# A change to a kernel

A Trainium2 kernel in raw Bass. Each change is traced through the code before it is run; then its result is given, and at the end why.

## The inputs

From the reference program:

~~~python
kernel_name = 'mk_metaformer_d4_conv_nhwc128_r4_2532b5'
~~~

The reference program's inputs, by name, type and shape:

~~~text
x: float32 [1, 128, 128, 32]
L0_conv_ln_in_w: float32 [32]
L0_conv_ln_in_b: float32 [32]
L0_conv_Wga: float32 [32, 32]
L0_conv_bga: float32 [32]
L0_conv_Wla: float32 [32, 32]
L0_conv_bla: float32 [32]
L0_conv_Wgb: float32 [32, 32]
L0_conv_bgb: float32 [32]
L0_conv_Wlb: float32 [32, 32]
L0_conv_blb: float32 [32]
L0_conv_ln_o_w: float32 [32]
L0_conv_ln_o_b: float32 [32]
L0_conv_Wgo: float32 [32, 32]
L0_conv_bgo: float32 [32]
L0_conv_Wlo: float32 [32, 32]
L0_conv_blo: float32 [32]
L0_ffn_gate_w: float32 [16, 32]
L0_ffn_gate_b: float32 [16]
L0_ffn_weight1: float32 [16, 33, 128]
L0_ffn_weight2: float32 [16, 129, 32]
L1_conv_mask: float32 [1, 128, 128]
L1_conv_w_ap: float32 [32, 32]
L1_conv_b_ap: float32 [32]
L1_conv_w_ag: float32 [32, 32]
L1_conv_b_ag: float32 [32]
L1_conv_w_bp: float32 [32, 32]
L1_conv_b_bp: float32 [32]
L1_conv_w_bg: float32 [32, 32]
L1_conv_b_bg: float32 [32]
L1_conv_w_g: float32 [32, 32]
L1_conv_b_g: float32 [32]
L1_conv_w_z: float32 [32, 32]
L1_conv_b_z: float32 [32]
L1_conv_ln_in_w: float32 [32]
L1_conv_ln_in_b: float32 [32]
L1_conv_ln_out_w: float32 [32]
L1_conv_ln_out_b: float32 [32]
L1_ffn_W: float32 [32, 32]
L1_ffn_V: float32 [32, 32]
L1_ffn_gamma: float32 [32]
L1_ffn_beta: float32 [32]
L2_conv_W: float32 [9, 32, 32]
L2_ffn_W: float32 [32, 32]
L2_ffn_V: float32 [32, 32]
L2_ffn_gamma: float32 [32]
L2_ffn_beta: float32 [32]
L3_conv_norm_g: float32 [32]
L3_conv_norm_b: float32 [32]
L3_conv_w1: float32 [32, 64]
L3_conv_b1: float32 [64]
L3_conv_w2: float32 [32, 64]
L3_conv_b2: float32 [64]
L3_conv_wg: float32 [32, 32]
L3_conv_bg: float32 [32]
L3_conv_onorm_g: float32 [32]
L3_conv_onorm_b: float32 [32]
L3_conv_wo: float32 [32, 32]
L3_conv_bo: float32 [32]
L3_ffn_router_w: float32 [32, 8]
L3_ffn_router_b: float32 [8]
L3_ffn_expert_w: float32 [8, 32, 32]
L3_ffn_expert_b: float32 [8, 32]
~~~

## The kernel

This version passes the check below. Parts that the changes do not touch are left out, as marked.

~~~python
from contextlib import ExitStack
import concourse.bass as bass
from concourse import mybir
from concourse.alu_op_type import AluOpType as ALU
F32 = mybir.dt.float32
I32 = mybir.dt.int32
BF16 = mybir.dt.bfloat16
ACT = mybir.ActivationFunctionType
AX = mybir.AxisListType
N = 128
C = 32
G, S = 4, 32
NC = N * C
GC = G * C
BANK = 512
Q = 8
LAG = 2
LOADS = 4
SQ = S // Q
E0, K0, H0 = 16, 8, 128
SEG = N // E0
SEGI = N // SEG
SEGT = SEGI * N
E3 = 8
SLOTS = 4
HALF_ROWS = G * C // 2
TAPS = 9
CHUNK = 16
WARM = 12
ROUNDS = ((CHUNK - WARM, WARM, 0), (0, CHUNK, WARM))
STEPS = WARM + CHUNK
STREAMS = 2
NCH = NC // CHUNK
NS = NCH // STREAMS
NCH_N = N // CHUNK
NS_N = NCH_N // STREAMS
STREAM_ORDER = ((0, 1), (1, 0))
ROWCH = N // CHUNK
ROWS_S = ROWCH // STREAMS
GENERAL_ROUNDS = G * NCH - 1
GENERAL_SCANS = ROWCH - 1
EPS, EPS_C = 1e-5, 1e-6
TRIS = ("L0", "L1", "L3")
# ... lines 44 to 50 stand in the diff
SCAN_TOL = 2.0 * FIXED_TOL
PAR = {}
_at = 0
for _name, _count in (
    [(f"{l}_w", 160) for l in ("L0", "L1", "L3")] + [(f"{l}_wo", 32) for l in ("L0", "L1", "L3")]
    + [(f"{l}_{v}", 1) for l in ("L0", "L1", "L3") for v in ("lnw", "lnb", "low", "lob")]
    + [("gate", E0), ("gate_b", 1), ("conv", TAPS * C)]
    + [(f"{l}_{v}", n) for l in ("R1", "R2") for v, n in (("W", C), ("VT", C), ("gamma", 1), ("beta", 1))]
    + [("router", E3), ("expert", E3 * C)]
):
    PAR[_name] = (_at, _count)
    _at += _count
NPAR = _at
ROW = {}
_at = 0
for _name, _count in ([(f"{l}_b", 160) for l in ("L0", "L1", "L3")] + [(f"{l}_bo", 32) for l in ("L0", "L1", "L3")]
                      + [("router_b", E3), ("expert_b", E3 * C)]):
    ROW[_name] = (_at, _count)
    _at += _count
NROW = _at
class Stage:
    def __init__(self, name, src, dst, scratch, eps, e2):
        self.name, self.s, self.at = name, {}, {}
        self.src, self.dst, self.scratch = src, dst, scratch
        self.eps, self.e2 = eps, e2
        self.ready = None
        self.function = None
        self.banks_free = []
        self.outputs_of = None
        self.wbank = self.wcol = 0
def build(nc, x_d, par_d, row_d, mask_d, w1_d, w2_d, w2l_d, out_d):
    with ExitStack() as ctx:
        def sb(name, shape, dt=F32):
            return ctx.enter_context(nc.sbuf_tensor(name, shape, dt))
        def sem(name):
            return ctx.enter_context(nc.semaphore(name))
        XR = sb("x_rows", [N, NC])
        XC = sb("x_cols", [N, NC])
        Z = sb("z", [N, NC])
        SQR = sb("squares", [N, NC])
        ZT = sb("z_t", [GC, S, N])
        AB = sb("ab", [N, 2 * NC])
        BT = ZT
        GATE = sb("gate", [N, NC])
        SIG = sb("sig", [N, SLOTS, 2 * GC])
        TMP = sb("tmp", [N, 2, 2 * BANK])
        par = sb("par", [GC, NPAR])
        row = sb("row", [1, NROW])
        mask = sb("mask", [N, N])
        stats = sb("stats", [N, 4, N])
        moments = sb("moments", [N, Q, SQ * G, 3])
        ident = sb("ident", [N, N])
        d32 = sb("d32", [N, C])
        d16 = sb("d16", [N, E0])
        e16 = sb("e16", [E0, SEG, E0])
        m4 = sb("m4", [N, G])
        m2 = sb("m2", [N, 2])
        m8 = sb("m8", [N, SEG])
        cent = sb("cent", [GC, GC])
        same32 = sb("same32", [N, G, C])
        same16 = sb("same16", [N, SEG, E0])
        shift = sb("shift", [N, N])
        eps = sb("eps", [N, 4])
        onesf = sb("onesf", [1, N])
        warm_out = sb("warm_out", [1, 32])
        wp = {l: sb(f"wp_{l}", [GC, 2, 5 * C]) for l in TRIS}
        wo = {l: sb(f"wo_{l}", [GC, 2, GC]) for l in TRIS}
        bo = {l: sb(f"bo_{l}", [N, C]) for l in TRIS}
        scaled = {l: sb(f"scaled_{l}", [GC, 5 * C]) for l in TRIS}
        wotmp = {l: sb(f"wotmp_{l}", [GC, GC + C]) for l in TRIS}
        lnb_at = {l: sb(f"lnb_at_{l}", [C, GC]) for l in TRIS}
        last = sb("last", [C, G, C])
        gate_cent = sb("gate_cent", [GC, E0])
        fold = sb("fold", [GC, GC])
        gw = sb("gw", [GC, 2, N])
        PSUM = ctx.enter_context(nc.psum_tensor("psum", [N, 8 * BANK], F32))
        def bank(b, cols=BANK, n=1):
            return PSUM[:, b * BANK:b * BANK + (n - 1) * BANK + cols]
# ... lines 129 to 139 left out
        par_in = sem("par_in")
# ... lines 141 to 177 left out
        f0 = stage("F0", "scale turn", "w_gate w_dve lg_ps lg_act pad best top neg cand_ps cand fin mk_ps mk sel exp esum tot_ps tot w wt_ps"
                   " wt_act wt_dve pool_ps pl plt_ps plt h_ps h o_ps outm_ps outm y_ps done", src=XC, eps=1, e2=0.0)
# ... lines 180 to 192 left out
        f0.ready = x_chunks(t0)
        t1.ready = [[(f0.s["done"], min(2 * (q % 4) + 2 + SEGI * (q // 4), SEGI // 2))] for q in range(Q)]
# ... lines 195 to 201 left out
        for L in (t0, t1, t3, f3):
            L.function = ACT.Sigmoid
        f0.function = ACT.Exp
        f0.outputs_of, r1.outputs_of = t0, t1
# ... lines 206 to 212 left out
        def over_c(t):
            return t.unsqueeze(3).to_broadcast([N, SQ, G, C])
# ... lines 215 to 219 left out
        def ln_dve_step(dve, L, u):
# ... lines 221 to 232 left out
            if 0 <= before < Q:
# ... lines 234 to 239 left out
                dve.tensor_tensor(Z4[:, r, :, 0:c], X4[:, r, :, 0:c],
                                  ln_moment(before, 1).unsqueeze(3).to_broadcast([N, SQ, G, c]), ALU.subtract)\
# ... lines 242 to 260 left out
        def ln_pool_step(pool, L, u):
            q = u - 1
            if 0 <= q < Q:
# ... lines 264 to 273 left out
                pool.tensor_tensor(Z4[:, r, :, 0:c], values[:, r, :, 0:c],
                                   RSTD[:, q].unsqueeze(3).to_broadcast([N, SQ, G, c]), ALU.mult).then_inc(L.s["z"], 1)
# ... lines 276 to 293 left out
        def turn_pe(pe, L, b, src, ps="zt_ps", act="zt_act", dve="zt_dve"):
            if b >= 2:
                pe.wait_ge(L.s[dve if b % 2 else act], L.at[dve if b % 2 else act] + b // 2)
            for k in range(4):
                m = pe.transpose(bank(b % 2)[:, k * N:(k + 1) * N], src(4 * b + k), ident[:, :])
            m.then_inc(L.s[ps], 1)
        def turn_copy(eng, L, b, dst, done, ps="zt_ps"):
# ... lines 301 to 312 left out
        def turn_z_pe(pe, L, b):
# ... lines 314 to 318 left out
            for k in range(4):
                m = pe.transpose(bank(b % 2)[:, k * N:(k + 1) * N], block_of(Z)(4 * b + k), ident[:, :])
# ... lines 321 to 324 left out
        def consts_pool(pool):
            pool.memset(ident[:, :], 0.0).then_inc(const_pool, 1)
            pool.wait_ge(const_pool, 1)
            pool.affine_select(out=ident[:, :], in_=ident[:, :], compare_op=ALU.not_equal, fill=1.0, base=0,
# ... lines 329 to 339 left out
        def consts_dve(dve):
            dve.wait_ge(const_pool, POOL_CONSTS)
            i3 = ident[:, :]
            dve.tensor_reduce(d32[:, :], i3.rearrange("p (g c) -> p c g", g=G), AX.X, ALU.add).then_inc(const_dve, 1)
            dve.tensor_reduce(m4[:, :], i3.rearrange("p (g c) -> p g c", g=G), AX.X, ALU.add).then_inc(const_dve, 1)
            dve.tensor_reduce(d16[:, :], i3.rearrange("p (s e) -> p e s", e=E0), AX.X, ALU.add).then_inc(const_dve, 1)
            dve.tensor_reduce(m8[:, :], i3.rearrange("p (s e) -> p s e", e=E0), AX.X, ALU.add).then_inc(const_dve, 1)
            dve.wait_ge(const_dve, 4)
            g_c = [N, G, C]
            dve.tensor_scalar(cent[:, :].rearrange("p (g c) -> p g c", g=G), m4[:, :].unsqueeze(2).to_broadcast(g_c),
                              -1.0 / C, None, ALU.mult).then_inc(const_dve, 1)
            dve.wait_ge(const_dve, 5)
            dve.tensor_tensor(cent[:, :], cent[:, :], ident[:, :], ALU.add).then_inc(const_dve, 1)
            dve.tensor_scalar(same32[:, :, :], d32[:, :].unsqueeze(1).to_broadcast(g_c), 1.0 / G, None, ALU.mult)\
                .then_inc(const_dve, 1)
            dve.tensor_copy(same16[:, :, :], d16[:, :].unsqueeze(1).to_broadcast([N, SEG, E0])).then_inc(const_dve, 1)
            dve.tensor_copy(e16[:, :, :], d16[0:E0, :].unsqueeze(1).to_broadcast([E0, SEG, E0])).then_inc(const_dve, 1)
            dve.tensor_scalar(fold[:, :].rearrange("p (g c) -> p g c", g=G), m4[:, :].unsqueeze(2).to_broadcast(g_c),
                              d32[:, C - 1:C], -1.0, ALU.mult, ALU.mult).then_inc(const_dve, 1)
            dve.wait_ge(const_dve, 10)
            dve.tensor_tensor(fold[:, :], fold[:, :], ident[:, :], ALU.add).then_inc(const_dve, 1)
            dve.tensor_tensor(m2[:, :], m4[:, 0:2], m4[:, 2:4], ALU.add).then_inc(const_dve, 1)
# ... lines 362 to 366 left out
        def by_groups(w, k):
            shape = [GC, k, G, C]
            return w.rearrange("p (k c) -> p k c", k=k).unsqueeze(2).to_broadcast(shape), \
                m4[:, :].unsqueeze(1).unsqueeze(3).to_broadcast(shape)
        TRI_W = 4
        def tri_weights1_dve(dve, L):
# ... lines 373 to 378 left out
            dve.tensor_tensor(wotmp[l][:, 0:GC].rearrange("p (g c) -> p g c", g=G),
                              wotmp[l][:, GC:].unsqueeze(1).to_broadcast([GC, G, C]),
                              m4[:, :].unsqueeze(2).to_broadcast([GC, G, C]), ALU.mult).then_inc(sm, 1)
        def tri_weights2_dve(dve, L):
# ... lines 383 to 385 left out
            dve.tensor_tensor(wp[l][:, :, :], bank(L.wbank)[:, 0:5 * C].unsqueeze(1).to_broadcast([GC, 2, 5 * C]),
                              m2[:, :].unsqueeze(2).to_broadcast([GC, 2, 5 * C]), ALU.mult).then_inc(sm, 1)
# ... lines 388 to 390 left out
            if L is t0:
                dve.tensor_copy(gate_cent[:, :], bank(L.wbank)[:, 320:320 + E0]).then_inc(f0.s["w_gate"], 1)
        def tri_weights_pe(pe, L):
# ... lines 394 to 396 left out
            pe.matmul(bank(L.wbank)[:, 160:192], pcol(f"{l}_lob", C).to_broadcast([C, N]), pcol(f"{l}_wo", C),
# ... lines 398 to 400 left out
            if L is t0:
                pe.matmul(bank(L.wbank)[:, 320:320 + E0], cent[:, :], pcol("gate"), start=True, stop=True)
# ... lines 403 to 412 left out
        def tri_pe(pe, L):
# ... lines 414 to 462 left out
            for b in range(S // 4):
                if b >= 2:
                    pe.wait_ge(L.s["kt"], L.at["kt"] + b - 1)
                for k in range(4):
                    m = pe.transpose(bank(b % 2)[:, k * N:(k + 1) * N], block_of(Z)(4 * b + k), ident[:, :])
# ... lines 468 to 517 left out
        def gate_bias(eng, L, b):
            cols = slice(b * BANK, (b + 1) * BANK)
            eng.wait_ge(L.s["gate"], L.at["gate"] + 4 * b + 4)
            eng.tensor_tensor(L.scratch[:, cols].rearrange("p (n c) -> p n c", c=C),
                              GATE[:, cols].rearrange("p (n c) -> p n c", c=C),
                              bo[L.name][:, :].unsqueeze(1).to_broadcast([N, 16, C]), ALU.mult)\
# ... lines 524 to 562 left out
                                  SQR[:, b * BANK:(b + 1) * BANK].rearrange("p (n c) -> p n c", c=C), AX.X, ALU.add)\
                    .then_inc(L.s["o_sum"], 1)
            def out_inverse(b):
                dve.wait_ge(L.s["o_std"], L.at["o_std"] + b + 1)
                dve.reciprocal(stats[:, 3, 16 * b:16 * b + 16], stats[:, 0, 16 * b:16 * b + 16]).then_inc(L.s["o_rstd"], 1)
            def out_gate(b):
                dve.wait_ge(L.s["o_rg"], L.at["o_rg"] + b + 1)
                if b >= 2:
                    dve.wait_ge(L.s["done"], L.at["done"] + b - 1)
                dve.tensor_tensor(TMP[:, b % 2, 0:BANK].rearrange("p (s h f) -> p h s f", s=4, h=2),
                                  o_bank(b)[:, :, :, 0, :],
                                  GATE[:, b * BANK:(b + 1) * BANK].rearrange("p (s h f) -> p h s f", s=4, h=2), ALU.mult)\
                    .then_inc(L.s["o_mul"], 1)
            for t in range(TRI_LN + LN_STEPS if after else S // 4 + 4):
                if 4 <= t < S // 4 + 4:
                    out_gate(t - 4)
                if 3 <= t < S // 4 + 3:
                    out_inverse(t - 3)
                if 2 <= t < S // 4 + 2:
                    out_sum(t - 2)
                if after:
                    ln_dve_step(dve, after, t - TRI_LN)
        def tri_pool(pool, L, after):
            X4 = blocks(L.src)
            XB = L.scratch
            pool.wait_ge(L.s["w_dve"], L.at["w_dve"] + TRI_W)
            for b in range(S // 4):
                gate_bias(pool, L, b)
                add_x(pool, L, b)
            pool.wait_ge(L.s["xb"], L.at["xb"] + S // 4)
            for t in range(TRI_LN + LN_STEPS if after else S // 4 + 4):
                b = t - 3
                if 0 <= b < S // 4:
                    pool.wait_ge(L.s["o_rstd"], L.at["o_rstd"] + b + 1)
                    g = GATE[:, b * BANK:(b + 1) * BANK].rearrange("p (n c) -> p n c", c=C)
                    pool.tensor_tensor(g, g, stats[:, 3, 16 * b:16 * b + 16].unsqueeze(2).to_broadcast([N, 16, C]),
                                       ALU.mult).then_inc(L.s["o_rg"], 1)
                b = t - 4
                if 0 <= b < S // 4:
                    pool.wait_ge(L.s["o_mul"], L.at["o_mul"] + b + 1)
                    pool.tensor_tensor(X4[:, :, 4 * b:4 * b + 4, :].rearrange("p g s c -> p s g c"),
                                       XB[:, b * BANK:(b + 1) * BANK].rearrange("p (s g c) -> p s g c", s=4, g=G),
                                       TMP[:, b % 2, 0:BANK].rearrange("p (s g c) -> p s g c", s=4, g=G), ALU.add)\
                        .then_inc(L.s["done"], 1)
                if after:
                    ln_pool_step(pool, after, t - TRI_LN)
        def turn_x_pe(pe, V):
            src = V.src[:, :].rearrange("p (n c) -> p c n", c=C)
            wait_all(pe, V.ready)
            for b in range(C // 4):
                if b >= 4:
                    pe.wait_ge(V.s["dve" if b % 2 else "act"], V.at["dve" if b % 2 else "act"] + b // 2 - 1)
                for k in range(4):
                    m = pe.transpose(bank(b % 4)[:, k * N:(k + 1) * N], src[:, 4 * b + k, :], ident[:, :])
                m.then_inc(V.s["ps"], 1)
        def turn_x_copy(eng, V, odd):
            dst = V.dst[:, :].rearrange("p (n c) -> p c n", c=C)
            for b in range(odd, C // 4, 2):
                eng.wait_ge(V.s["ps"], V.at["ps"] + b + 1)
                src = bank(b % 4).rearrange("p (c n) -> p c n", c=4)
                if odd:
                    eng.tensor_copy(dst[:, 4 * b:4 * b + 4, :], src).then_inc(V.s["dve"], 1)
                else:
                    eng.activation(dst[:, 4 * b:4 * b + 4, :], src, ACT.Copy).then_inc(V.s["act"], 1)
        LOG = AB[:, 0:SEGT + K0]
        REPL = AB[:, SEGT + K0:2 * (SEGT + K0)]
        PROB = SQR[:, 0:SEGT]
        WGT = SQR[:, SEGT:2 * SEGT]
        WT = GATE[:, 0:SEGI * N].rearrange("p (i f) -> p i f", i=SEGI)
        PM = TMP[:, 0, 0:SEG * C].rearrange("p (s c) -> p s c", s=SEG)
        best = sb("best", [N, 4 * K0])
        top = sb("top", [N, 6, K0])
# ... lines 635 to 644 stand in the diff
            v = gw[:, :, :].rearrange("p q (b r e) -> p q b r e", b=G, r=2)
            dve.wait_ge(f0.s["w_gate"], f0.at["w_gate"] + 1)
            for q in range(2):
                dve.tensor_tensor(v[:, q, :, q, :], gate_cent[:, :].unsqueeze(1).to_broadcast([GC, G, E0]),
                                  m4[:, :].unsqueeze(2).to_broadcast([GC, G, E0]), ALU.mult).then_inc(f0.s["w_dve"], 1)
        def f0_pe(pe):
            L = f0
            pe.wait_ge(L.s["w_dve"], L.at["w_dve"] + 2)
            for b in range(-1, S // 4):
                if b + 1 < S // 4:
                    turn_z_pe(pe, L, b + 1)
                if b >= 0:
                    q, r = b // 4, b % 4
                    wait_output_read(pe, L, b)
                    pe.wait_ge(L.s["zt"], L.at["zt"] + b + 1)
                    m = pe.matmul(bank(AS_FREED[r]), gw[:, q, :], ZT[:, 4 * b:4 * b + 4, :], start=(q == 0), stop=(q == 1))
                    if q == 1:
                        m.then_inc(L.s["lg_ps"], 1)
            tri_weights_pe(pe, t1)
            pe.wait_ge(L.s["top"], L.at["top"] + 1)
            for s in range(SEG):
                m = pe.matmul(bank(6)[0:E0, s * K0:(s + 1) * K0], ident[:, s * E0:(s + 1) * E0], top[:, 0, :],
                              start=True, stop=True)
            m.then_inc(L.s["cand_ps"], 1)
            pe.wait_ge(L.s["fin"], L.at["fin"] + 4)
            pe.matmul(bank(7)[:, 0:SEG * K0 + 1], e16[:, :, :], cand[:, 3, :], start=True, stop=True)\
                .then_inc(L.s["mk_ps"], 1)
            pe.wait_ge(L.s["lg_act"], L.at["lg_act"] + 4)
            later_weights_pe(pe)
            zi = Z[:, :].rearrange("p (r i g c) -> p i g r c", r=2, i=SEGI, g=G)
            def pool_rows(b):
                name = "wt_dve" if b % 2 else "wt_act"
                pe.wait_ge(L.s[name], L.at[name] + b // 2 + 1)
                for i in range(4 * b, 4 * b + 4):
                    m = pe.matmul(bank(7)[:, 128:128 + SEG * C], WT[:, i, :], zi[:, i], start=(i == 0), stop=(i == SEGI - 1))
                return m
            for b in range(SEGI // 4):
                pe.wait_ge(L.s["w"], L.at["w"] + b + 1)
                if b >= 2:
                    pe.wait_ge(L.s["wt_dve" if b % 2 else "wt_act"], L.at["wt_dve" if b % 2 else "wt_act"] + b // 2)
                for k in range(4):
                    i = 4 * b + k
                    m = pe.transpose(bank(2 + b % 2)[:, k * N:(k + 1) * N], WGT[:, i * N:(i + 1) * N], ident[:, :])
                m.then_inc(L.s["wt_ps"], 1)
                if b == 1:
                    pe.wait_ge(L.s["esum"], L.at["esum"] + 1)
                    pe.matmul(bank(6)[:, 256:257], same16[:, :, :], small[:, 4:5], start=True, stop=True)\
                        .then_inc(L.s["tot_ps"], 1)
                if b >= 1:
# ... lines 694 to 709 stand in the diff
            pe.wait_ge(L.s["outm"], L.at["outm"] + 1)
            for V, count in ((t1, TRI_W), (t3, TRI_W), (f3, 2), (r1, 1), (r2, 1)):
                pe.wait_ge(V.s["w_dve"], V.at["w_dve"] + count)
            for b in range(SEGI // 2):
                if b >= 4:
                    pe.wait_ge(L.s["done"], L.at["done"] + b - 3)
                for k in range(2):
                    i = 2 * b + k
                    m = pe.matmul(bank(2 + b % 4)[:, k * SEG * C:(k + 1) * SEG * C], WGT[:, i * N:(i + 1) * N],
                                  outm[:, :, :], start=True, stop=True)
                m.then_inc(L.s["y_ps"], 1)
        def f0_act(act):
            L = f0
            for b in range(4):
                act.wait_ge(L.s["lg_ps"], L.at["lg_ps"] + b + 1)
                act.activation(LOG[:, b * BANK:(b + 1) * BANK], bank(AS_FREED[b]), ACT.Identity, bias=pcol("gate_b"))\
                    .then_inc(L.s["lg_act"], 1)
            act.wait_ge(L.s["neg"], L.at["neg"] + 1)
            act.activation(PROB, LOG[:, 0:SEGT], ACT.Exp, bias=small[:, 0:1], accum_out=small[:, 1:2])\
                .then_inc(L.s["exp"], 1)
            act.wait_ge(L.s["mk"], L.at["mk"] + 2)
            act.activation(small[:, 3:4], small[:, 6:7], ACT.Exp, bias=top[:, 0, 0:1], scale=-1.0)\
                .then_inc(L.s["exp"], 1)
            warm_table(act, ACT.Gelu)
            for b in range(0, SEGI // 4, 2):
# ... lines 735 to 746 stand in the diff
                dve.wait_ge(L.s["lg_act"], L.at["lg_act"] + b + 1)
                dve.max(best[:, b * K0:(b + 1) * K0], LOG[:, b * BANK:(b + 1) * BANK]).then_inc(L.s["best"], 1)
            dve.wait_ge(L.s["best"], L.at["best"] + 4)
# ... lines 750 to 756 stand in the diff
            dve.wait_ge(L.s["cand"], L.at["cand"] + 1)
            dve.max(cand[:, 1, 0:K0], cand[:, 0, 0:nk]).then_inc(L.s["fin"], 1)
            dve.wait_ge(L.s["fin"], L.at["fin"] + 1)
            dve.match_replace(out=cand[:, 2, 0:nk], in_to_replace=cand[:, 1, 0:K0], in_values=cand[:, 0, 0:nk],
                              imm_value=-3.0 * FAR).then_inc(L.s["fin"], 1)
            dve.wait_ge(L.s["fin"], L.at["fin"] + 2)
            dve.tensor_tensor(cand[:, 3, 0:nk], cand[:, 2, 0:nk], cand[:, 0, 0:nk], ALU.not_equal).then_inc(L.s["fin"], 1)
            dve.tensor_copy(cand[:, 3, nk:nk + 1], cand[:, 1, 0:1]).then_inc(L.s["fin"], 1)
            dve.wait_ge(L.s["mk_ps"], L.at["mk_ps"] + 1)
            seg = TMP[:, 1, 0:nk].rearrange("p (s k) -> p s k", s=SEG)
            dve.tensor_tensor(seg, bank(7, nk).rearrange("p (s k) -> p s k", s=SEG),
                              m8[:, :].unsqueeze(2).to_broadcast([N, SEG, K0]), ALU.mult).then_inc(L.s["mk"], 1)
            dve.tensor_copy(small[:, 6:7], bank(7)[:, nk:nk + 1]).then_inc(L.s["mk"], 1)
            dve.wait_ge(L.s["mk"], L.at["mk"] + 1)
            dve.tensor_reduce(top[:, 1, :], seg.rearrange("p s k -> p k s"), AX.X, ALU.add).then_inc(L.s["sel"], 1)
            dve.wait_ge(L.s["sel"], L.at["sel"] + 1)
            dve.tensor_tensor(top[:, 2, :], top[:, 1, :], top[:, 0, :], ALU.mult).then_inc(L.s["sel"], 1)
            dve.tensor_scalar(top[:, 3, :], top[:, 1, :], -1.0, FAR, ALU.add, ALU.mult).then_inc(L.s["sel"], 1)
            dve.wait_ge(L.s["sel"], L.at["sel"] + 3)
            dve.tensor_tensor(top[:, 4, :], top[:, 2, :], top[:, 3, :], ALU.add).then_inc(L.s["sel"], 1)
            dve.wait_ge(L.s["sel"], L.at["sel"] + 4)
            dve.match_replace(out=REPL, in_to_replace=top[:, 4, :], in_values=LOG, imm_value=-3.0 * FAR)\
                .then_inc(L.s["sel"], 1)
            dve.wait_ge(L.s["sel"], L.at["sel"] + 5)
            dve.wait_ge(L.s["exp"], L.at["exp"] + 1)
            for b in range(SEGI // 4):
                cols = slice(b * BANK, (b + 1) * BANK)
                dve.scalar_tensor_tensor(out=WGT[:, cols], in0=REPL[:, cols], scalar=-2.0 * FAR, in1=PROB[:, cols],
                                         op0=ALU.is_lt, op1=ALU.mult).then_inc(L.s["w"], 1)
            dve.wait_ge(L.s["exp"], L.at["exp"] + 2)
            dve.tensor_tensor(small[:, 4:5], small[:, 1:2], small[:, 3:4], ALU.mult).then_inc(L.s["esum"], 1)
            for b in range(1, SEGI // 4, 2):
                dve.wait_ge(L.s["wt_ps"], L.at["wt_ps"] + b + 1)
                dve.tensor_copy(WT[:, 4 * b:4 * b + 4, :], bank(2 + b % 2)).then_inc(L.s["wt_dve"], 1)
                if b == 1:
                    dve.wait_ge(L.s["tot_ps"], L.at["tot_ps"] + 1)
                    dve.reciprocal(small[:, 2:3], bank(6)[:, 256:257]).then_inc(L.s["tot"], 1)
                    dve.wait_ge(L.s["tot"], L.at["tot"] + 1)
                    dve.tensor_tensor(small[:, 5:6], small[:, 2:3], small[:, 3:4], ALU.mult).then_inc(L.s["tot"], 1)
                    later_weights_dve(dve)
            dve.wait_ge(L.s["pool_ps"], L.at["pool_ps"] + 1)
            own = m8[:, :].unsqueeze(2).to_broadcast([N, SEG, C])
            dve.wait_ge(L.s["tot"], L.at["tot"] + 2)
            dve.scalar_tensor_tensor(out=PM, in0=bank(7)[:, 128:128 + SEG * C].rearrange("p (s c) -> p s c", s=SEG),
                                     scalar=small[:, 5:6], in1=own, op0=ALU.mult, op1=ALU.mult)\
                .then_inc(L.s["pl"], 1)
            dve.wait_ge(L.s["pl"], L.at["pl"] + 1)
            dve.tensor_reduce(pool32[:, :], PM.rearrange("p s c -> p c s"), AX.X, ALU.add).then_inc(L.s["pl"], 1)
# ... lines 805 to 814 stand in the diff
            dve.wait_ge(L.s["outm_ps"], L.at["outm_ps"] + 1)
            dve.scalar_tensor_tensor(out=outm[:, :, :], in0=bank(6)[:, 352:352 + C].unsqueeze(1).to_broadcast([N, SEG, C]),
                                     scalar=small[:, 5:6], in1=own, op0=ALU.mult, op1=ALU.mult)\
                .then_inc(L.s["outm"], 1)
            xi = XC[:, :].rearrange("p (s i c) -> p i s c", s=SEG, i=SEGI)
            for b in range(SEGI // 2):
                dve.wait_ge(L.s["y_ps"], L.at["y_ps"] + b + 1)
                for k in range(2):
                    x = xi[:, 2 * b + k]
                    i = dve.tensor_tensor(x, x, bank(2 + b % 4)[:, k * SEG * C:(k + 1) * SEG * C]
                                          .rearrange("p (s c) -> p s c", s=SEG), ALU.add)
                i.then_inc(L.s["done"], 1)
                if b % 2:
                    ln_dve_step(dve, t1, b // 2)
            for u in range(SEGI // 4, LN_STEPS):
                ln_dve_step(dve, t1, u)
        Y = AB[:, 0:(N + 1) * S].rearrange("p (n s) -> p n s", s=S)
        inner = Y[:, CHUNK:N:CHUNK, :]
        old = sb("old", [GC, NCH_N - 1, S])
        moved = sb("moved", [GC, NCH_N, S])
        bns = sb("bns", [GC, 8, 6])
        mv = sb("mv", [GC, 12])
        flag_f = sb("flag_f", [1, 1])
        flag_i = sb("flag_i", [1, 1], I32)
        wbn = sb("wbn", [GC, GC])
        wbnt = sb("wbnt", [GC, GC])
        w_cent = sb("w_cent", [GC, C + 1])
        rec_w = {}
        for L in (r1, r2):
            rec_w[L.name] = {k: sb(f"{L.name}_{k}", [GC, GC]) for k in ("wbd", "wraw", "vt")}
            rec_w[L.name] |= {"wbn": wbn, "wbnt": wbnt}
        def rec_weights1_dve(dve, L):
            W, w = rec_w[L.name], pcol(f"{L.name}_W")
            g_c = [GC, G, C]
            groups = m4[:, :].unsqueeze(2).to_broadcast(g_c)
            dve.tensor_reduce(w_cent[:, 0:1], w, AX.X, ALU.add).then_inc(L.s["w_sum"], 1)
            dve.tensor_tensor(W["vt"][:, :].rearrange("p (g c) -> p g c", g=G),
                              pcol(f"{L.name}_VT").unsqueeze(1).to_broadcast(g_c), groups, ALU.mult).then_inc(L.s["w_half"], 1)
            dve.wait_ge(L.s["w_sum"], L.at["w_sum"] + 1)
            dve.tensor_scalar(w_cent[:, 1:], w, float(C), w_cent[:, 0:1], ALU.mult, ALU.subtract).then_inc(L.s["w_cent"], 1)
            dve.wait_ge(L.s["w_cent"], L.at["w_cent"] + 1)
            dve.scalar_tensor_tensor(out=W["wbd"][:, :].rearrange("p (g c) -> p g c", g=G),
                                     in0=w_cent[:, 1:].unsqueeze(1).to_broadcast(g_c), scalar=1.0 / C, in1=groups,
                                     op0=ALU.mult, op1=ALU.mult).then_inc(L.s["w_half"], 1)
        def rec_weights2_dve(dve, L):
            dve.wait_ge(L.s["w_pe"], L.at["w_pe"] + 1)
            dve.tensor_copy(rec_w[L.name]["wraw"][:, :], bank(L.wbank)[:, L.wcol:L.wcol + GC]).then_inc(L.s["w_dve"], 1)
        def rec_weights_pe(pe, L):
            pe.wait_ge(L.s["w_half"], L.at["w_half"] + 2)
            pe.transpose(bank(L.wbank)[:, L.wcol:L.wcol + GC], rec_w[L.name]["wbd"][:, :], ident[:, :])\
                .then_inc(L.s["w_pe"], 1)
        ZTIME = ZT[:, :, :].rearrange("p s f -> p (s f)").rearrange("p (n s) -> p n s", s=S)
        def chunks(t, off, h):
            return t[:, bass.ds(off + h * NS_N * CHUNK, NS_N, CHUNK), :]
        def rec_step(pe, L, off, k, h):
            W, o = rec_w[L.name], bank(2 * h + k, NS)
            return (pe.matmul(o, W["wbnt"][:, :], chunks(ZTIME, off, h), start=True, stop=False),
                    lambda: pe.matmul(o, W["vt"][:, :], chunks(Y, off, h), start=False, stop=True))
        def rec_pe(pe, L):
            W = rec_w[L.name]
            def turn_y(b):
                for s in range(4 * b, 4 * b + 4):
                    m = pe.transpose(bank(4 + b % 4)[:, s % 4 * N:(s % 4 + 1) * N], Y[:, 1:, s], ident[:, :])
                return m
            pe.wait_ge(L.s["w_dve"], L.at["w_dve"] + 1)
            for b in range(-1, 8):
                if b < 7:
                    turn_z_pe(pe, L, b + 1)
                if b < 0:
                    continue
                wait_output_read(pe, L, b)
                pe.wait_ge(L.s["zt"], L.at["zt"] + b + 1)
# ... lines 887 to 896 left out
            pe.transpose(bank(6)[:, 0:GC], W["wbn"][:, :], ident[:, :]).then_inc(L.s["bn_ps"], 1)
# ... lines 898 to 917 left out
            pe.transpose(bank(1)[0:1, 0:GC], mv[:, 10:11], ident[:, :]).then_inc(L.s["chk_ps"], 1)
# ... lines 919 to 977 left out
        def rec_dve(dve, L, after):
# ... lines 979 to 986 left out
            dve.tensor_tensor(mv[:, 2:3], mv[:, 0:1], bank(6, 1), ALU.subtract).then_inc(L.s["bn"], 1)
# ... lines 988 to 1000 left out
            dve.tensor_tensor(mv[:, 9:10], pcol(f"{L.name}_beta"), mv[:, 11:12], ALU.subtract).then_inc(L.s["bnw"], 1)
# ... lines 1002 to 1011 left out
            dve.tensor_tensor(moved[:, 1:, :], inner, old[:, :, :], ALU.subtract).then_inc(L.s["chk"], 1)
            dve.tensor_tensor(moved[:, 0, 1:], Y[:, N, 0:S - 1], Y[:, 0, 1:], ALU.subtract).then_inc(L.s["chk"], 1)
            dve.wait_ge(L.s["edge_ps"], L.at["edge_ps"] + 2)
            dve.tensor_tensor(moved[:, 0, 0:1], bank(0, 1), Y[:, 0, 0:1], ALU.subtract).then_inc(L.s["chk"], 1)
# ... lines 1016 to 1071 left out
        def scan_pe(pe):
# ... lines 1073 to 1076 left out
            def turn_rows(b):
                for n in range(4 * b, 4 * b + 4):
                    m = pe.transpose(bank(4 + b % 4)[:, n % 4 * N:(n % 4 + 1) * N], SCN[:, 1:, 1 + n], ident[:, :])
# ... lines 1080 to 1099 left out
            pe.matmul(bank(1)[0:1, 0:GC], mv[:, 11:12], ident[:, :], start=True, stop=False)
            pe.wait_ge(L.s["chk"], L.at["chk"] + 2)
            pe.matmul(bank(1)[0:1, 0:GC], mv[:, 10:11], ident[:, :], start=False, stop=True).then_inc(L.s["chk_ps"], 1)
# ... lines 1103 to 1123 left out
        def scan_dve(dve):
# ... lines 1125 to 1151 left out
            dve.tensor_tensor(differ.rearrange("p (k n) -> p k n", n=NB), kept, ends, ALU.subtract)\
# ... lines 1153 to 1193 left out
        def f3_weights_pool(pool):
            for e in range(E3):
                pool.memset(rank[:, e:e + 1], float(E3 - e)).then_inc(f3.s["rank"], 1)
        def f3_weights_dve(dve):
# ... lines 1198 to 1200 left out
            dve.tensor_tensor(wr[:, :, :], src[:, 0:E3].unsqueeze(1).to_broadcast([GC, G, E3]),
                              m4[:, :].unsqueeze(2).to_broadcast([GC, G, E3]), ALU.mult).then_inc(L.s["w_dve"], 1)
            dve.tensor_tensor(we[:, :, :], src[:, E3:F3_COLS].unsqueeze(1).to_broadcast([GC, 2, E3 * C]),
                              m2[:, :].unsqueeze(2).to_broadcast([GC, 2, E3 * C]), ALU.mult).then_inc(L.s["w_dve"], 1)
# ... lines 1205 to 1208 left out
        def f3_pe(pe):
# ... lines 1210 to 1241 left out
            def add_up(j):
# ... lines 1243 to 1252 left out
                pe.matmul(o, ident[:, :], HALVES[:, j % 4, 0, :, :], start=True, stop=False)
                for e in (2, 3):
                    pe.matmul(o[:, 0:GC], ident[:, :], HALVES[:, j % 4, e, 0, :], start=False, stop=False)
                pe.matmul(o, ident[:, :], HALVES[:, j % 4, 1, :, :], start=False, stop=True).then_inc(L.s["e_sum"], 1)
# ... lines 1257 to 1268 left out
        def f3_dve(dve):
# ... lines 1270 to 1276 left out
            def per_e(t):
                return t.unsqueeze(2).to_broadcast([N, N, E3])
            ranks = rank[:, :].unsqueeze(1).to_broadcast([N, N, E3])
            dve.wait_ge(L.s["rank"], L.at["rank"] + E3)
            dve.wait_ge(L.s["rt_ps"], L.at["rt_ps"] + 1)
            def choose(logits, m, rm, hot, r, second=False):
                then(dve.tensor_reduce(m, logits, AX.X, ALU.max))
                if second:
                    dve.tensor_tensor(DIF, M1, M2, ALU.subtract).then_inc(L.s["diff"], 1)
# ... lines 1286 to 1289 left out
            choose(LOGITS, M1, R1M, RT[1], RANK1)
            then(dve.scalar_tensor_tensor(out=RT[2], in0=RT[1], scalar=-FAR, in1=LOGITS, op0=ALU.mult, op1=ALU.add))
            choose(RT[2], M2, R2M, RT[3], RANK2, second=True)
            dve.wait_ge(L.s["sg"], L.at["sg"] + 2)
            then(dve.tensor_tensor(RT[3], RT[3], per_e(W2S), ALU.mult))
            dve.wait_ge(L.s["hot"], L.at["hot"] + 1)
            then(dve.tensor_tensor(RT[4], RT[5], RT[3], ALU.add))
            wts = RT[4].rearrange("p (s g) e -> p s e g", g=G)
            def weigh(s):
                dve.wait_ge(L.s["e_ps"], L.at["e_ps"] + s + 1)
                if s >= 4:
                    dve.wait_ge(L.s["e_half"], L.at["e_half"] + s - 3)
                dve.tensor_tensor(WEIGHED[:, s % 4, :].rearrange("p (e g c) -> p e g c", e=E3, g=G), f3_out(s),
                                  wts[:, s].unsqueeze(3).to_broadcast([N, E3, G, C]), ALU.mult).then_inc(L.s["e_mul"], 1)
            def add_pair(j):
                dve.wait_ge(L.s["e_sum"], L.at["e_sum"] + j + 1)
                dve.tensor_tensor(pair_x(j), pair_x(j), bank(6 + j % 2, 2 * GC).rearrange("p (s g c) -> p s g c", s=2, g=G),
                                  ALU.add).then_inc(L.s["done"], 1)
            for j in range(EPAIRS):
                weigh(2 * j)
                weigh(2 * j + 1)
                if j >= SUM_LAG:
                    add_pair(j - SUM_LAG)
            dve.wait_ge(L.s["e_mul"], L.at["e_mul"] + S)
            half_sum(dve, S - 1, "e_last")
            dve.wait_ge(L.s["e_last"], L.at["e_last"] + 1)
            quarter_sum(dve, EPAIRS - 1, "e_last")
            for j in range(EPAIRS - SUM_LAG, EPAIRS):
                add_pair(j)
        def pair_x(j):
            return blocks(XC)[:, :, 2 * j:2 * j + 2, :].rearrange("p g s c -> p s g c")
        def half_sum(eng, s, done="e_half"):
            halves = WEIGHED[:, s % 4, :].rearrange("p (a e f) -> p a e f", a=2, f=GC)
            eng.tensor_tensor(HALVES[:, s // 2 % 4, :, s % 2, :], halves[:, 0], halves[:, 1], ALU.add)\
                .then_inc(f3.s[done], 1)
        def quarter_sum(eng, j, done="e_quart"):
            halves = HALVES[:, j % 4, :, 1, :]
            eng.tensor_tensor(halves[:, 0:2], halves[:, 0:2], halves[:, 2:4], ALU.add).then_inc(f3.s[done], 1)
        def f3_pool(pool):
            L = f3
            pool.wait_ge(L.s["sg"], L.at["sg"] + 1)
            pool.tensor_tensor(RT[5], RT[1], W1S.unsqueeze(2).to_broadcast([N, N, E3]), ALU.mult).then_inc(L.s["hot"], 1)
            for s in range(S - 1):
                pool.wait_ge(L.s["e_mul"], L.at["e_mul"] + s + 1)
                if s >= 8:
                    pool.wait_ge(L.s["e_sum"], L.at["e_sum"] + s // 2 - 3)
                half_sum(pool, s)
                if s % 2:
                    pool.wait_ge(L.s["e_half"], L.at["e_half"] + s + 1)
                    quarter_sum(pool, s // 2)
        for L, b, col in ((t0, 2, 0), (t1, 0, 0), (t3, 1, 0), (f3, 4, 0), (r1, 5, 0), (r2, 5, GC)):
            L.wbank, L.wcol = b, col
        def later_weights_pe(pe):
            tri_weights_pe(pe, t3)
            f3_weights_pe(pe)
            rec_weights_pe(pe, r1)
            rec_weights_pe(pe, r2)
        def later_weights_dve(dve):
            tri_weights2_dve(dve, t1)
            tri_weights2_dve(dve, t3)
            f3_weights_dve(dve)
            rec_weights2_dve(dve, r1)
            rec_weights2_dve(dve, r2)
        block = ctx.enter_context(nc.Block())
        @block.sync
        def _(sp):
            XC4, D4 = blocks(XC), x_d.rearrange("(g s) j c -> j g s c", g=G)
            for q in range(LOADS):
                if q == 1:
                    sp.dma_start(par[:, :], par_d).then_inc(par_first, 16)
                    sp.dma_start(row[:, :], row_d).then_inc(par_first, 16)
                r = slice(q * S // LOADS, (q + 1) * S // LOADS)
# ... lines 1362 to 1368 stand in the diff
            for b in range(S // 4):
                sp.wait_ge(f3.s["done"], f3.at["done"] + 2 * b + 2)
                for g in range(G):
                    sp.dma_start(out4[:, g, 4 * b:4 * b + 4, :], XC4[:, g, 4 * b:4 * b + 4, :]).then_inc(out_stored, 16)
            sp.wait_ge(out_stored, 16 * G * (S // 4))
        @block.gpsimd
        def _(pool):
            consts_pool(pool)
            f3_weights_pool(pool)
            ln_pool(pool, t0)
            scan_weights_pool(pool)
            tri_pool(pool, t0, f0)
            f0_pool(pool)
            ln_pool(pool, t1)
            tri_pool(pool, t1, r1)
            rec_pool(pool, r1)
            ln_pool(pool, sc)
            scan_pool(pool)
            ln_pool(pool, r2)
            rec_pool(pool, r2)
            ln_pool(pool, t3)
            tri_pool(pool, t3, f3)
            f3_pool(pool)
        @block.scalar
        def _(act):
            ln_act(act, t0)
            tri_act(act, t0, f0)
            f0_act(act)
            ln_act(act, t1)
            tri_act(act, t1, r1)
            rec_act(act, r1)
            turn_x_copy(act, v1, 0)
            ln_act(act, sc)
            turn_x_copy(act, v2, 0)
            ln_act(act, r2)
            rec_act(act, r2)
            ln_act(act, t3)
            tri_act(act, t3, f3)
            f3_act(act)
        @block.vector
        def _(dve):
            consts_dve(dve)
            ln_dve_step(dve, t0, 0)
            dve.wait_ge(par_first, PAR_FIRST)
            tri_weights1_dve(dve, t0)
            for u in range(1, LN_STEPS):
                ln_dve_step(dve, t0, u)
                if u == 1:
                    tri_weights2_dve(dve, t0)
            tri_dve(dve, t0, f0)
            f0_dve(dve)
            tri_dve(dve, t1, r1)
            rec_dve(dve, r1, None)
            turn_x_copy(dve, v1, 1)
            ln_dve(dve, sc)
            scan_dve(dve)
            turn_x_copy(dve, v2, 1)
            ln_dve(dve, r2)
            rec_dve(dve, r2, t3)
            tri_dve(dve, t3, f3)
            f3_dve(dve)
        @block.tensor
        def _(pe):
            pe.wait_ge(par_first, PAR_FIRST)
            tri_weights_pe(pe, t0)
            tri_pe(pe, t0)
            f0_pe(pe)
            tri_pe(pe, t1)
            rec_pe(pe, r1)
            turn_x_pe(pe, v1)
            scan_pe(pe)
            turn_x_pe(pe, v2)
# ... lines 1441 to 1443 left out
def packed(inputs, np):
# ... lines 1445 to 1451 left out
    parts = [mat(np.concatenate([i[L0 + n] for n in ("Wga", "Wgb", "Wla", "Wlb", "Wgo")], 1)),
             mat(np.concatenate([i[L1 + n] for n in ("w_ag", "w_bg", "w_ap", "w_bp", "w_g")], 1)),
             mat(np.concatenate([i[L3 + n] for n in ("w2", "w1", "wg")], 1)),
# ... lines 1455 to 1469 left out
    return {
# ... lines 1471 to 1474 left out
        "w1": np.asarray(i[F0 + "weight1"]).transpose(1, 0, 2),
        "w2": np.asarray(i[F0 + "weight2"])[:, 0:H0].transpose(1, 0, 2),
        "w2l": np.asarray(i[F0 + "weight2"])[:, H0].T,
# ... lines 1478 to 1492 left out
~~~

## The check

Each version is built for the chip and then run in the instruction-level simulator with its race detector on. The run must end, and the outputs must be finite and agree with the reference within bounds. A version can fail by a data race, a semaphore race, a deadlock, NaN or inf, wrong values, a read of memory that it has not written, or a refusal by the build. The simulator fills memory that was never written with NaN and refuses most reads of bytes that still belong to an earlier tile.

## Change 1, to the kernel above

~~~diff
--- before.py
+++ after.py
@@ -44,7 +44,7 @@
 POOL_CONSTS = 11
 DVE_CONSTS = 12
 PAR_FIRST = 16 * 2
-PAR_LOADS = 16 * 4
+PAR_LOADS = 16 * (3 + G + 1)
 SCAN_COPIES = 36
 FAR = 1.0e30
 FIXED_TOL = 2.0 ** -22
@@ -635,10 +635,13 @@
         cand = sb("cand", [E0, 4, SEG * K0 + 1])
         small = sb("small", [N, 16])
         pool32 = sb("pool32", [N, C])
-        w1 = sb("w1", [C + 1, E0, H0])
+        pool_g = sb("pool_g", [N, G, C])
+        w1 = sb("w1", [GC, E0 // G, H0])
+        w1_bias = sb("w1_bias", [E0, H0])
         w2 = sb("w2", [H0, E0, C])
         w2l = sb("w2l", [C, E0])
-        hid = sb("hid", [N, 2, E0])
+        hid = sb("hid", [N, E0])
+        pooled = sb("pooled", [GC, E0 // G, G])
         o2 = sb("o2", [C, SEG, E0])
         outm = sb("outm", [N, SEG, C])
         def f0_weights_dve(dve):
@@ -694,16 +697,17 @@
                     pool_rows(b - 1)
             pool_rows(SEGI // 4 - 1).then_inc(L.s["pool_ps"], 1)
             pe.wait_ge(L.s["pl"], L.at["pl"] + 4)
-            pe.matmul(bank(6)[0:C, 264:264 + E0], pool32[:, :], d16[:, :], start=True, stop=True).then_inc(L.s["plt_ps"], 1)
+            pe.matmul(bank(6)[:, 264:264 + E0], pool_g[:, :, :], d16[:, :], start=True, stop=True).then_inc(L.s["plt_ps"], 1)
+            pe.wait_ge(par_in, PAR_LOADS)
+            pe.matmul(bank(6)[:, 288:288 + E0], w1_bias[:, :], ident[0:E0, 0:E0], start=True, stop=False)
             pe.wait_ge(L.s["plt"], L.at["plt"] + 1)
-            pe.wait_ge(L.s["pad"], L.at["pad"] + 2)
-            pe.wait_ge(par_in, PAR_LOADS)
-            for e in range(E0):
-                m = pe.matmul(bank(6)[:, 288 + e:289 + e], w1[:, e, :], hid[0:C + 1, 0, e:e + 1], start=True, stop=True)
+            for k in range(E0 // G):
+                m = pe.matmul(bank(6)[:, 288 + k * G:288 + (k + 1) * G], w1[:, k, :], pooled[:, k, :],
+                              start=False, stop=(k == E0 // G - 1))
             m.then_inc(L.s["h_ps"], 1)
             pe.wait_ge(L.s["h"], L.at["h"] + 1)
             for e in range(E0):
-                m = pe.matmul(bank(6)[0:C, 320 + e:321 + e], w2[:, e, :], hid[:, 1, e:e + 1], start=True, stop=True)
+                m = pe.matmul(bank(6)[0:C, 320 + e:321 + e], w2[:, e, :], hid[:, e:e + 1], start=True, stop=True)
             m.then_inc(L.s["o_ps"], 1)
             pe.wait_ge(L.s["plt"], L.at["plt"] + 2)
             pe.matmul(bank(6)[:, 352:352 + C], o2[:, :, :], ident[0:C, 0:C], start=True, stop=True).then_inc(L.s["outm_ps"], 1)
@@ -735,12 +739,10 @@
                 act.wait_ge(L.s["wt_ps"], L.at["wt_ps"] + b + 1)
                 act.activation(WT[:, 4 * b:4 * b + 4, :], bank(2 + b % 2), ACT.Copy).then_inc(L.s["wt_act"], 1)
             act.wait_ge(L.s["h_ps"], L.at["h_ps"] + 1)
-            act.activation(hid[:, 1, :], bank(6)[:, 288:288 + E0], ACT.Gelu).then_inc(L.s["h"], 1)
+            act.activation(hid[:, :], bank(6)[:, 288:288 + E0], ACT.Gelu).then_inc(L.s["h"], 1)
         def f0_pool(pool):
             pool.memset(LOG[:, SEGT:], -FAR).then_inc(f0.s["pad"], 1)
             pool.wait_ge(f0.s["pad"], 1)
-            pool.memset(hid[C:C + 1, 0, :], 1.0).then_inc(f0.s["pad"], 1)
-            pool.wait_ge(f0.s["pad"], 2)
         def f0_dve(dve):
             L = f0
             for b in range(4):
@@ -750,7 +752,7 @@
             dve.max(top[:, 0, :], best[:, :]).then_inc(L.s["top"], 1)
             dve.wait_ge(L.s["top"], L.at["top"] + 1)
             dve.tensor_scalar(small[:, 0:1], top[:, 0, 0:1], -1.0, None, ALU.mult).then_inc(L.s["neg"], 1)
-            dve.wait_ge(L.s["pad"], L.at["pad"] + 2)
+            dve.wait_ge(L.s["pad"], L.at["pad"] + 1)
             dve.wait_ge(L.s["cand_ps"], L.at["cand_ps"] + 1)
             nk = SEG * K0
             dve.tensor_copy(cand[:, 0, 0:nk], bank(6)[0:E0, 0:nk]).then_inc(L.s["cand"], 1)
@@ -805,10 +807,13 @@
             dve.wait_ge(L.s["pl"], L.at["pl"] + 2)
             dve.tensor_reduce(small[:, 7:8], pool32[:, :], AX.X, ALU.add).then_inc(L.s["pl"], 1)
             dve.wait_ge(L.s["pl"], L.at["pl"] + 3)
-            dve.tensor_scalar(pool32[:, :], pool32[:, :], float(C), small[:, 7:8], ALU.mult, ALU.subtract)\
-                .then_inc(L.s["pl"], 1)
+            dve.tensor_scalar(pool_g[:, :, :], pool32[:, :].unsqueeze(1).to_broadcast([N, G, C]), float(C), small[:, 7:8],
+                              ALU.mult, ALU.subtract).then_inc(L.s["pl"], 1)
             dve.wait_ge(L.s["plt_ps"], L.at["plt_ps"] + 1)
-            dve.tensor_scalar(hid[0:C, 0, :], bank(6)[0:C, 264:264 + E0], 1.0 / C, None, ALU.mult).then_inc(L.s["plt"], 1)
+            dve.scalar_tensor_tensor(out=pooled[:, :, :],
+                                     in0=bank(6)[:, 264:264 + E0].rearrange("p (k r) -> p k r", r=G), scalar=1.0 / C,
+                                     in1=m4[:, :].unsqueeze(1).to_broadcast([GC, E0 // G, G]), op0=ALU.mult, op1=ALU.mult)\
+                .then_inc(L.s["plt"], 1)
             dve.wait_ge(L.s["o_ps"], L.at["o_ps"] + 1)
             dve.tensor_tensor(o2[:, :, :], bank(6)[0:C, 320:320 + E0].unsqueeze(1).to_broadcast([C, SEG, E0]),
                               w2l[:, :].unsqueeze(1).to_broadcast([C, SEG, E0]), ALU.add).then_inc(L.s["plt"], 1)
@@ -1362,7 +1367,9 @@
                 for g in range(G):
                     sp.dma_start(XC4[:, g, r, :], D4[:, g, r, :]).then_inc(x_in[q], 16)
             sp.dma_start(mask[:, :], mask_d).then_inc(par_in, 16)
-            sp.dma_start(w1[:, :, :], w1_d).then_inc(par_in, 16)
+            for r in range(G):
+                sp.dma_start(w1[r * C:(r + 1) * C, :, :], w1_d[0:C, r:E0:G, :]).then_inc(par_in, 16)
+            sp.dma_start(w1_bias[:, :], w1_d[C:C + 1, :, :].rearrange("o e h -> (o e) h")).then_inc(par_in, 16)
             sp.dma_start(w2[:, :, :], w2_d).then_inc(par_in, 16)
             sp.dma_start(w2l[:, :], w2l_d).then_inc(par_in, 16)
             out4 = out_d.rearrange("(g s) j c -> j g s c", g=G)
~~~

### Trace

1. Diff in order.
- `PAR_LOADS`: 64 becomes 16 * (3 + 4 + 1) = 128, on semaphore `par_in`.
- Buffers: new `pool_g` [128,4,32], `w1_bias` [16,128], `pooled` [128,4,4]; `w1` becomes [128,4,128]; `hid` becomes [128,16].
- `f0_pe`: the `plt_ps` matmul writes bank 6 columns 264:280 on 128 partitions. The `par_in` wait moves up, a bias matmul into 288:304 is added before the `plt` wait, and 16 matmuls become 4 accumulating ones. The `pad` wait is gone.
- `f0_act`: Gelu writes `hid[:, :]`.
- `f0_pool`: the ones memset and its wait are removed. `f0_dve` waits for `pad` + 1.
- `f0_dve`: writes `pool_g`, then `pooled` from bank 6 columns 264:280 with `m4`.
- sync: four `w1` loads and one `w1_bias` load.

2. Does the load count match? `par_in` gets mask 1, `w1` 4, bias 1, `w2` 1, `w2l` 1, which is 8 DMAs or 128. The wait equals the full total, so no partial completion can satisfy it. The omitted uses of `par_in` cannot be judged.

3. Space. `w1` was 16*128*4 = 8192 B per partition and is now 2048 B. Additions are 512 (`pool_g`) + 512 (`w1_bias`) + 64 (`pooled`), and `hid` loses 64. The total shrinks.

4. Are the new DMAs shaped correctly? For r = 0, `w1[0:32]` [32,4,128] takes `w1_d[0:C, 0:16:4, :]`, experts 0,4,8,12. For r = 3, `w1[96:128]` takes experts 3,7,11,15. So `w1[32r+c, k, h]` holds expert 4k+r. The bias source row C, [1,16,128], becomes [16,128]. Partitions step only in dim 0 and the last dim is contiguous. The four destinations are disjoint and together cover all 128 partitions.

5. Removed memset. It wrote the ones row at `hid[C:C+1, 0, :]`. No printed reader of that row is left; the bias matmul replaces it. `pad` now reaches 1 from the LOG memset. Pool waits for 1 and DVE waits for at + 1, so no wait is left hanging. The padding `LOG[:, SEGT:]` is still ordered before `match_replace` reads LOG.

6. `pool_g`. DVE waits for `pl` + 3 after the reduce into `small[:, 7:8]`, reads `pool32`, and writes all [128,4,32] values. That is the fourth `pl` increment. PE waits for `pl` + 4 before loading `pool_g[:, :, :]`, a K=128, M=128 operand. The moving operand `d16` has 16 columns. The result at partition 32g+c, column e, is the same for each g. The last `pool32` write is at `pl` + 2, and the scalar has its wait.

7. `pooled`. In0 is bank 6 as [128,4,4], in1 is `m4` broadcast over k, and the scalar is 1/32. One input is in PSUM and one in SBUF, which is legal for VectorE. The value at (32r+c, k, r') is nonzero only where r = r'. For k = 0 the matmul writes columns 288:292, experts 0..3; for k = 2 it writes 296:300, experts 8..11; for k = 3 it writes 300:304, experts 12..15. The contraction over 128 partitions leaves only the 32 rows of r', giving w1[c, 4k+r'] times the pooled value. This matches the old sum.

8. Accumulation bits. The bias matmul has lhsT `w1_bias` [16,128] and rhs `ident[0:16,0:16]`, giving bias[e,h] at (h,e). `start=True` sets the bits of columns 288:304 in all four quadrants. The four following matmuls have `start=False` and add. Between the first and last of them PE issues no other matmul, so no other `start=True` clears bank 6. The clear touches bits only, so the data in 264:280 remains. Does the stale `cand`/`tot` content matter? No, it lies in other columns.

9. Does the bias matmul overlap another engine's access to bank 6? PE order is: the plt matmul, which increments `plt_ps`; then `pe.wait_ge(par_in, PAR_LOADS)`; then the bias matmul into `bank(6)[:, 288:288 + E0]`; and only then `pe.wait_ge(L.s["plt"], L.at["plt"] + 1)`. DVE is released by `plt_ps` + 1 and reads `bank(6)[:, 264:264 + E0]` on 128 partitions, incrementing `plt`. `par_in` comes from early loads and is not tied to DVE. Nothing orders the DVE read against the bias write. The bytes differ (column 264 is at byte 1056, 288 at 1152), but both are in bank 6 and in all four quadrants. The Trainium skill, in "PSUM — Partial Sum Buffer", says that a TensorE write and a VectorE read collide in one bank and quadrant even at disjoint columns, and it calls for guarding by bank and quadrant.

10. Did the removed order close this before? The old first write to 288 followed the `plt` wait, so the DVE read was complete. That wait now stands after the bias matmul. No other line between them names a DVE semaphore.

11. Other bank 6 pairs. The four accumulating matmuls wait for `plt` + 1. ACT reads 288:304 after `h_ps`; PE writes 320:336 only after `h`; DVE reads 320 after `o_ps`; PE writes 352 after `plt` + 2. The earlier `tot` read precedes `pl` on DVE, and PE's plt matmul waits for `pl` + 4. All of these remain ordered by whole bank, so the new pair is the only unordered one in this bank in this stage.

12. `hid`. ACT writes [128,16] and PE reads `hid[:, e:e + 1]` after `h` + 1. The shape fits K=128, N=1. No deadlock: DVE needs only `plt_ps`, which PE issues before any new wait, and the loads do not depend on PE.

13. Weighing. Arithmetic, counts, shapes and initialisation close. The remaining fault is the unordered bank 6 pair: PE bias write against DVE pooled read. It is a missing edge on every schedule, though an actual overlap in time depends on how quickly DVE starts after `plt_ps`, and the bytes are disjoint. With a detector that works by bank, the forecast is a PSUM bank conflict; if it compares only bytes, or the short matmul finishes first, the version would pass.

Verdict before the run: it fails with a data race (chance of passing: 35 in 100).

### Result

The version failed with a data race.

~~~text
PsumBankConflict: PSUM bank conflict (core 0): DVE READ(psum) and the earlier PE WRITE(psum) both use PSUM bank 6, partitions 0-31, and nothing orders them: the earlier instruction is PE instruction #363 and engine DVE is only synchronized with PE instructions through #362.
Prior Instruction I-4608 :  PE Matmult wait:S[par_in]>=128 out=[dt.float32@psum_set+3360:[[4096, 128], [1, 16]]] in=[dt.float32@ident_set:[[128, 16], [1, 16]], dt.float32@w1_bias_set:[[128, 16], [1, 128]]] start_tensor_calc=True stop_tensor_calc=False tile_size=(32, 128) tile_position=(0, 0) 
Current Instruction I-2441 : DVE TensorScalarPtr wait:S[F0_plt_ps]>=1 out=[dt.float32@pooled_set:[[16, 128], [1, 16]]] in=[dt.float32@psum_set+3336:[[4096, 128], [1, 16]], 0.03125, dt.float32@m4_set:[[4, 128], [0, 4], [1, 4]]] op0=AluOpType.mult reverse0=False op1=AluOpType.mult reverse1=False apply_transpose=False is_tensor_scalar_addr=False is_scalar_tensor_tensor=True is_tensor_tensor_scan=False negate_second_output=False  update:S[F0_plt]++1
~~~

## Trying a fix

Step 9 found this fault: I-4608, the `w1_bias` matmul into bank 6, waits only for `par_in` at 128, while I-2441, the DVE `pooled` read, waits for `F0_plt_ps` at 1. The bias matmul needs the `plt` wait ahead of it, as the old first write had.

~~~diff
--- before.py
+++ after.py
@@ -700,6 +700,6 @@
             pe.matmul(bank(6)[:, 264:264 + E0], pool_g[:, :, :], d16[:, :], start=True, stop=True).then_inc(L.s["plt_ps"], 1)
             pe.wait_ge(par_in, PAR_LOADS)
+            pe.wait_ge(L.s["plt"], L.at["plt"] + 1)
             pe.matmul(bank(6)[:, 288:288 + E0], w1_bias[:, :], ident[0:E0, 0:E0], start=True, stop=False)
-            pe.wait_ge(L.s["plt"], L.at["plt"] + 1)
             for k in range(E0 // G):
                 m = pe.matmul(bank(6)[:, 288 + k * G:288 + (k + 1) * G], w1[:, k, :], pooled[:, k, :],
~~~

The increment of `plt` comes from the DVE instruction that reads columns 264:280, so the wait orders that read before the bias write. DVE needs only `plt_ps`, already issued, so no cycle arises. The bias matmul still opens the sum with `start=True`, and no count or buffer changes. What remains is a second fault hidden behind the first, perhaps in omitted uses of `par_in`; the printed bank 6 pairs are ordered. Chance of passing: 93 in 100.

The patched version passed the check.

The pass confirms that the missing order was the only fault the check found. The patch cures it: the bias write now follows DVE's `pooled` read. It gives up only the overlap of the bias matmul with that read, which the bank rule forbids while both use bank 6. Moving the `plt_ps` increment onto the bias matmul would also order the pair and keep the hoist, but that was not run. The patched version was not run on a chip.

## Why change 1 failed

The Trainium skill, in "PSUM — Partial Sum Buffer", gives the rule: accesses by two engines to one bank and quadrant need an order, even at disjoint columns.

A chip is exposed too: that page measured `PSUM_COLLISION`, status 1004 and wrong reads when such accesses overlap. Whether these two short ones would overlap was not run.

The trace in hindsight. The forecast of a data race was right, by the right cause. Step 9 decided it, and step 10 named the wait that had protected the old order.

Step 13 is false in "the short matmul finishes first, the version would pass": the check objects that "nothing orders them", so the missing edge fails the version whichever access ends first. The result also settles that step's doubt about "compares only bytes": columns 264:280 and 288:304 are disjoint and were still refused.

The recounts of `par_in` (8 loads, 128), `w1` (8192 to 2048 bytes) and the byte offsets 1056 and 1152 hold. Step 2 left the omitted uses of `par_in` open. The patched version keeps the same loads and the same accumulation, so its pass supports steps 2, 4, 7 and 8 in the simulator.

To carry over. When a matmul is hoisted above a wait on another engine's PSUM read, check that read against the matmul's whole bank and quadrants, not its columns.
